# A change to a kernel

A Trainium2 kernel in raw Bass for eight cores. Each change is traced through the code before it is run; then its result is given, and at the end why.

## The inputs

From the reference program:

~~~python
kernel_name = 'mk_adaln_d1_jaxref_2048_7e5292'
~~~

The reference program's inputs, by name, type and shape, before any split over the cores:

~~~text
L0_attn_x: float32 [8, 2048, 2048]
L0_attn_Wq: float32 [2048, 2048]
L0_attn_Wk: float32 [2048, 512]
L0_attn_Wv: float32 [2048, 512]
L0_attn_Wo: float32 [2048, 2048]
L0_ffn_gate_w: float32 [2048, 6144]
L0_ffn_up_w: float32 [2048, 6144]
L0_ffn_down_w: float32 [6144, 2048]
L0_ffn_gate_scale: float32 [6144]
L0_ffn_up_scale: float32 [6144]
L0_ffn_down_scale: float32 [2048]
L0_c: float32 [8, 2048]
L0_wmod: float32 [2048, 12288]
~~~

## The kernel

This version passes the check below. Parts that the changes do not touch are left out, as marked.

~~~python
import math
from contextlib import ExitStack
import numpy as np
import concourse.bass as bass
import concourse.mybir as mybir
from concourse.bass_utils import run_bass_kernel_spmd
F32 = mybir.dt.float32
BF16 = mybir.dt.bfloat16
F8 = mybir.dt.float8e4
AF = mybir.ActivationFunctionType
ALU = mybir.AluOpType
AX = mybir.AxisListType
D = 2048
T = 2048
NK = 16
H, HK, HD = 16, 4, 128
I = 6144
NM = 48
EPS = 1e-5
QSCALE = 1.0 / math.sqrt(HD)
BIG = 1e30
SA, CA, GA_, SB, CB, GB_ = range(6)
_CACHE = {}
MODS = [(v, s) for s in range(4) for v in (SB, CB)]
MOD_STEP = [0, 1, 2, 3, 4, 5, 7, 8]
WB_SEQ = [["wv"] + [("m",) + MODS[i] for i in range(6)] + ["wq2"]
          + [("m", GA_, s) for s in range(4)],
          ["wk", "wq1"] + [("m",) + MODS[i] for i in (6, 7)] + ["wq3"]]
def attention_plan():
    plan = [[] for _ in range(262)]
    def put(tiles, first, slots):
        n = 16 * len(tiles)
        for i in range(n):
            sl = plan[first + i * slots // n]
            tile, kc = tiles[i // 16], i % 16
            if sl and sl[-1][0] == tile:
                sl[-1][2] = kc + 1
            else:
                sl.append([tile, kc, kc + 1])
    for j in range(15):
        tiles = [("q", j + 1, r) for r in range(4)]
        if j in MOD_STEP:
            tiles.append(("m",) + MODS[MOD_STEP.index(j)])
        if j == 12:
            tiles.insert(2, ("m", GA_, 0))
        if j == 13:
            tiles.insert(1, ("m", GA_, 1))
        if j == 14:
            tiles.insert(0, ("m", GA_, 2))
        put(tiles, 16 * j, 16)
    put([("m", GA_, 3)] + [("wo", t) for t in range(4)], 240, 20)
    return plan
PLAN = attention_plan()
HEAD = ([("k", tt, kh) for tt in range(2) for kh in range(4)]
        + [("v", tc) for tc in range(8, 16)]
        + [("k", tt, kh) for tt in range(2, 4) for kh in range(4)])
SA_BEHIND = {("k", 0, 3): 0, ("k", 1, 1): 1, ("k", 1, 3): 2, ("v", 9): 3,
             ("v", 11): 4, ("v", 14): 5, ("k", 2, 1): 6, ("k", 3, 1): 7}
def dense_order():
    order = [("m", CA, s) for s in range(4)]
    order += [("v", tc) for tc in range(8)]
    for tile in HEAD:
        order.append(tile)
        if tile in SA_BEHIND:
            order.append(("sa", SA_BEHIND[tile]))
    order += [("b", 0), ("b", 1)]
    order += [("q", 0, r) for r in range(4)]
    for sl in PLAN:
        order += [tile for tile, lo, hi in sl if hi == 16]
    order += [("wo", t) for t in range(4, 64)]
    return order
ORDER = dense_order()
IDX = {key: i for i, key in enumerate(ORDER)}
LN1 = [(b, dc) for b in range(4) for dc in range(16)]
LN2_WO = {w0 + i: (16 * b + 2 * i, 16 * b + 2 * i + 2)
          for b, w0 in enumerate((19, 35, 51)) for i in range(8)}
LN2_FF = {2 + i: (48 + 2 * i, 50 + 2 * i) for i in range(8)}
FF_MOD = {52: 0, 62: 1, 72: 2, 82: 3}
DN_LAG = [6 * tc // 8 for tc in range(8)]
NSL = 262
def pos(b):
    return (b + 2) % 4
def key_blocks(qc):
    return min(qc + 1, 5)
def build():
    nc = bass.Bass("TRN2", target_bir_lowering=False)
    stack = ExitStack()
    def dram(name, shape, dtype, kind):
        return nc.dram_tensor(name, shape, dtype, kind=kind).ap()
    xin = dram("x", [T, D], F32, "ExternalInput")
    wq = dram("wq", [D, H * HD], F32, "ExternalInput")
    wk = dram("wk", [D, HK * HD], F32, "ExternalInput")
    wv = dram("wv", [D, HK * HD], F32, "ExternalInput")
# ... lines 94 to 106 left out
    BASE, LIMIT = 16640, 229344
    def sb(name, shape, dtype, off):
        size = int(np.prod(shape[1:])) * mybir.dt.size(dtype)
        assert off % 32 == 0 and off + size <= LIMIT, (name, off, size)
        return nc.alloc_sbuf_tensor_at(name, shape, dtype, offset=off)
    O_S = BASE
    id_bf = sb("id_bf", [128, 128], BF16, O_S)
# ... lines 114 to 117 left out
    gsus = sb("gsus", [128, 96], F32, O_S + 1664)
    modc = sb("modc", [128, 4, 16], F32, O_S + 2048)
    bn = sb("bn", [128, 2, 24], F32, O_S + 2304)
    mv = sb("mv", [128, 32, 2], F32, O_S + 2496)
    vare = sb("vare", [128, 32], F32, O_S + 2752)
    sd = sb("sd", [128, 32], F32, O_S + 2880)
# ... lines 124 to 127 left out
    junk = sb("junk", [128, 2, 128], F32, O_S + 3232)
    bias = sb("bias", [128, 2, 4], F32, O_S + 4256)
    O_C = O_S + 4608
    csib = sb("csib", [128, 16, 128], BF16, O_C)
    wot = sb("wot", [128, 2, 512], F32, O_C)
    O_H = O_C + 4096
    h = sb("h", [128, 4, 16, 512], BF16, O_H)
    wos = sb("wos", [128, 4, 16, 512], BF16, O_H)
    fuse = sb("fuse", [128, NM, 1024], BF16, O_H)
    O_A = O_H + 65536
    at = sb("at", [128, 4, 16, 512], BF16, O_A)
    O_K = O_A + 65536
    k_fm = [sb("k_fm%d" % g, [128, T], BF16, off) for g, off in
            enumerate((O_A + 45056, O_A + 61440, O_K + 4096, O_K + 12288))]
    v_two = [sb("v_two0", [128, 2, 8192], BF16, O_A + 12288),
             sb("v_two1", [128, 2, 4096], BF16, O_K)]
    gu8 = sb("gu8", [128, 2, 2, 16, 512], F8, O_A + 32768)
    ga_b = sb("ga_b", [128, D], F32, O_K)
    gb_b = sb("gb_b", [128, D], F32, O_K)
    ds_b = sb("ds_b", [128, 4, 512], F32, O_K + 8192)
    yx = sb("yx", [128, 2, 512], F32, O_K + 8192)
    yt = sb("yt", [128, 2, 512], F32, O_K + 12288)
    O_B = O_K + 16384
    wb = sb("wb", [128, 2, 16, 512], BF16, O_B)
    x1c = [sb("x1c%d" % i, [128, D], F32, off) for i, off in
           enumerate((O_B + 16384, O_B + 24576, O_K + 8192))]
    ws = sb("ws", [128, 16, 512], BF16, O_B + 16384)
    O_Q = O_B + 32768
    q_fm = sb("q_fm", [128, 2, 4, 512], BF16, O_Q)
    s_p = sb("s_p", [128, 3, 640], BF16, O_Q + 8192)
    s_pt = sb("s_pt", [128, 2, 5, 4, 128], BF16, O_Q + 12032)
    h2st = sb("h2st", [128, 3, 512], BF16, O_Q + 16384)
    sy = sb("sy", [128, 2, 512], BF16, O_Q + 19456)
    h2b = [sb("h2b0", [128, 16, 512], BF16, O_B),
           sb("h2b1", [128, 16, 512], BF16, O_Q)]
    wa = [sb("wa%d" % i, [128, 16, 512], BF16, off) for i, off in
          enumerate((O_Q, O_H + 49152, O_H + 32768, O_K))]
    sah = sb("sah", [128, 2, 16, 256], BF16, O_Q)
    xs = [sb("xs%d" % i, [128, D], F32, O_A + 16384 * i + 4096) for i in range(2)]
    wq0 = [sb("wq0%d" % i, [128, 8, 512], BF16, O_A + 16384 * i + 4096)
           for i in range(2)]
    xh_at = [O_A + 16384 * (2 + i // 3) + 4096 * (i % 3) for i in range(6)]
    xh_at += [O_A, O_A + 16384]
    xh1 = [sb("xh1%d" % i, [128, D], BF16, xh_at[i]) for i in range(8)]
    sarep = sb("sarep", [128, 16, 128], BF16, O_A + 32768 + 4096)
    xh2 = [sb("xh2%d" % b, [128, 4, D], BF16, off) for b, off in
           enumerate((O_Q, O_A + 32768, O_A + 49152, O_A))]
    d8 = [sb("d8%d" % i, [128, 8, 512], F8, O_B + 16384 + 4096 * i)
          for i in range(4)]
    d8.append(sb("d84", [128, 8, 512], F8, O_C))
    d8 += [sb("d8%d" % i, [128, 8, 512], F8, O_A + 49152 + 4096 * (i - 5))
           for i in range(5, 8)]
    PSf = nc.alloc_psum_tensor("PSf", [128, 4096], F32)
    def bank(i, w=512):
        return PSf[:, 512 * i:512 * i + w]
    def sem(name):
        return stack.enter_context(nc.semaphore(name))
    d_c = sem("d_c")
    d_k = sem("d_k")
    d_m = sem("d_m")
    d_x = [sem("d_x%d" % i) for i in range(2)]
    d_wa = [sem("d_wa%d" % i) for i in range(4)]
    d_sah = [sem("d_sah%d" % i) for i in range(2)]
    d_wq0 = sem("d_wq0")
    d_wb = [sem("d_wb%d" % i) for i in range(2)]
    d_wo = [sem("d_wo%d" % i) for i in range(4)]
    d_ws = sem("d_ws")
    d_xr = [sem("d_xr%d" % i) for i in range(3)]
    d_x1 = [sem("d_x1%d" % i) for i in range(3)]
    d_gu = [sem("d_gu%d" % i) for i in range(2)]
    d_d8 = [sem("d_d8%d" % i) for i in range(8)]
    d_ds = sem("d_ds")
    d_hs = [sem("d_hs%d" % i) for i in range(3)]
    d_h2 = [sem("d_h2%d" % i) for i in range(2)]
    d_yx = [sem("d_yx%d" % i) for i in range(2)]
    d_y = [sem("d_y%d" % i) for i in range(2)]
# ... lines 204 to 208 left out
    ln_rs = sem("ln_rs")
    ln_xh = sem("ln_xh")
    ln_mm = sem("ln_mm")
    ln_ea = sem("ln_ea")
# ... lines 213 to 215 left out
    mod_c = sem("mod_c")
    sa_rep = sem("sa_rep")
    bias_c = sem("bias_c")
    hs_d = sem("hs_d")
    kb_d = sem("kb_d")
    kb_p = sem("kb_p")
    dt_mm = sem("dt_mm")
    dt_fr = [sem("dt_fr%d" % i) for i in range(2)]
    at_qk = sem("at_qk")
# ... lines 225 to 244 left out
    def slab(w, c0, n=512):
        return w[:, c0:c0 + n].rearrange("(c p) n -> p c n", p=128)
    def done(*tile):
        return IDX[tile] + 1
    def landed(*what):
        key = what[0] if len(what) == 1 else what
        for slot in range(2):
            if key in WB_SEQ[slot]:
                return slot, 16 * (WB_SEQ[slot].index(key) + 1)
    def x1_landed(e):
        e.wait_ge(d_x1[0], 96)
        e.wait_ge(d_x1[1], 80)
        e.wait_ge(d_x1[2], 80)
    def sync_program(e):
        e.dma_start(cvec[:, :], c_p).then_inc(d_c, 16)
        e.dma_start(gsus[:, :], gu_p).then_inc(d_c, 16)
        for n in range(16):
            if n >= 2:
                e.wait_ge(ln_xh, n - 1)
            e.dma_start(xs[n % 2][:, :],
                        xin[n * 128:(n + 1) * 128, :]).then_inc(d_x[n % 2], 16)
        def load_x(tc):
            e.dma_start(x1c[tc % 3][:, :], xin[tc * 128:(tc + 1) * 128, :]
                        ).then_inc(d_xr[tc % 3], 16)
        def store_h2(i):
            e.wait_ge(l2_ev, i + 1)
            i -= 32
            e.dma_start(h2s[:, i // 16, i % 16, :],
                        h2st[:, i % 3, :]).then_inc(d_hs[i % 3], 16)
        e.wait_ge(dt_mm, done("q", 15, 3))
        load_x(0)
        load_x(1)
        e.wait_ge(at_av, 64)
        load_x(2)
        for w in range(64):
            tc = w // 4
            if w % 4 == 3:
                e.wait_ge(wo_x1, w + 1)
                e.dma_start(x1s[tc * 128:(tc + 1) * 128, :],
                            x1c[tc % 3][:, :]).then_inc(d_x1[tc % 3], 16)
                if 1 <= tc and tc + 2 < 16:
                    e.wait_ge(d_x1[(tc - 1) % 3], 16 * ((tc - 1) // 3 + 1))
                    e.wait_ge(ln_xh, 16 + tc)
                    load_x(tc + 2)
            if w in LN2_WO:
# ... lines 290 to 294 left out
        x1_landed(e)
        e.wait_ge(ln_xh, 32)
        for s in range(4):
            e.dma_start(ds_b[:, s, :], ds_p[:, s * 512:(s + 1) * 512]
# ... lines 299 to 307 left out
            def load_yx(t):
                g = 32 * f + t
                s, tok = t // 8, f * 1024 + t % 8 * 128
                if g >= 2:
                    e.wait_ge(dn_y, g - 1)
                e.dma_start(yx[:, g % 2, :],
                            x1s[tok:tok + 128, s * 512:(s + 1) * 512]
                            ).then_inc(d_yx[g % 2], 16)
# ... lines 316 to 327 left out
    def gpsimd_program(e):
        e.dma_start(id_bf[:, :], ident).then_inc(d_k, 16)
        e.dma_start(s_mask[:, :, :], mask).then_inc(d_m, 16)
        def load_ca(s):
            e.dma_start(wa[s][:, :, :], slab(wmod, CA * D + s * 512)
                        ).then_inc(d_wa[s], 16)
        def load_sa(i):
            if i < 2:
                e.wait_ge(dt_mm, done("m", CA, 0))
            else:
                e.wait_ge(dt_mm, done("sa", i - 2))
            e.dma_start(sah[:, i % 2, :, :], slab(wmod, SA * D + i * 256, 256)
                        ).then_inc(d_sah[i % 2], 16)
        def load_wb(slot, w, c0):
            e.dma_start(wb[:, slot, :, :], slab(w, c0)).then_inc(d_wb[slot], 16)
        def load_mod(v, s):
            load_wb(landed("m", v, s)[0], wmod, v * D + s * 512)
        for s in range(4):
            load_ca(s)
        load_wb(0, wv, 0)
        load_wb(1, wk, 0)
        for i in range(5):
            load_sa(i)
        e.wait_ge(ln_xh, 16)
        for i in range(2):
            e.dma_start(wq0[i][:, :, :], wq[1024 * i:1024 * (i + 1), 0:512]
                        .rearrange("(c p) n -> p c n", p=128)).then_inc(d_wq0, 16)
        for i in range(5, 8):
            load_sa(i)
        e.wait_ge(bias_c, 2)
        load_mod(*MODS[0])
        load_wb(1, wq, 512)
        for g in range(1, 4):
            e.tensor_scalar(k_fm[g][:, :], k_fm[g][:, :], bias[:, 1, g:g + 1], None,
                            ALU.add).then_inc(kb_p, 1)
        for i in range(1, 3):
            e.wait_ge(dt_mm, done("m", *MODS[i - 1]))
            load_mod(*MODS[i])
        for i in range(3, 6):
            e.wait_ge(dt_mm, done("m", *MODS[i - 1]))
            load_mod(*MODS[i])
        e.wait_ge(dt_mm, done("m", *MODS[5]))
        load_wb(0, wq, 1024)
        e.wait_ge(dt_mm, done("q", 7, 3))
        load_mod(*MODS[6])
        e.wait_ge(dt_mm, done("m", *MODS[6]))
        load_mod(*MODS[7])
        e.wait_ge(dt_mm, done("m", *MODS[7]))
        load_wb(1, wq, 1536)
        for s in range(4):
            if s == 0:
                e.wait_ge(dt_mm, done("q", 11, 3))
            else:
                e.wait_ge(dt_mm, done("m", GA_, s - 1))
            load_mod(GA_, s)
            e.wait_ge(dt_mm, done("q", 12 + s, 3))
            e.dma_start(wos[:, s, :, :], slab(wo, s * 512)).then_inc(d_wo[s], 16)
        def load_gu(n):
            p = n % 12
            e.dma_start(gu8[:, n % 2, 0, :, :], slab(gw, p * 512)).then_inc(
                d_gu[n % 2], 16)
            e.dma_start(gu8[:, n % 2, 1, :, :], slab(uw, p * 512)).then_inc(
                d_gu[n % 2], 16)
        def load_d8(n):
            s, pc = n % 24 // 6, n % 6
            o = n - 8
            if o >= 0:
                if o % 6 == 5:
                    e.wait_ge(dn_mm, 8 * (o // 6 + 1))
                else:
                    e.wait_ge(dn_pc, 5 * (o // 6) + o % 6 + 1)
            e.dma_start(d8[n % 8][:, :, :],
                        dw[pc * 1024:(pc + 1) * 1024, s * 512:(s + 1) * 512]
                        .rearrange("(c p) n -> p c n", p=128)).then_inc(
                            d_d8[n % 8], 16)
        def load_gb(s):
            e.dma_start(ws[:, :, :], slab(wmod, GB_ * D + s * 512)).then_inc(d_ws, 16)
# ... lines 405 to 408 left out
        for p in range(2, 12):
            e.wait_ge(gu_mm, 8 * (p - 1))
            load_gu(p)
            if p == 6:
                x1_landed(e)
                e.wait_ge(ln_xh, 32)
                load_gb(0)
            if p in (8, 9, 10):
# ... lines 417 to 434 left out
    def tensor_program(e):
        def four(dst, chunks, dc):
            for c in range(4):
                mm = e.transpose(dst.bitcast(BF16)[:, c * 128:(c + 1) * 128],
                                 chunks[c][:, dc * 128:(dc + 1) * 128], id_bf[:, :])
            return mm
        def ln1_tile(L):
            b, dc = LN1[L]
            if dc == 0:
                e.wait_ge(ln_xh, 4 * (b + 1))
            if L >= 4:
                e.wait_ge(ln_ea if L % 2 == 0 else ln_ed, L // 2 - 1)
            k = b % 2 * 4
            four(bank(L % 4), xh1[k:k + 4], dc).then_inc(ln_mm, 1)
        def ln2_tile(i, base):
            b, dc = i // 16, i % 16
            if dc == 0:
                e.wait_ge(ln_xh, 20 + 4 * b)
            if i >= 4:
                e.wait_ge(l2_ev, i - 3)
            four(bank(base + i % 4), [xh2[b][:, c, :] for c in range(4)], dc
                 ).then_inc(l2_mm, 1)
        def dense(tile, lo=0, hi=16):
            t = IDX[tile]
            out = bank(6 + t % 2)
# ... lines 460 to 497 left out
            elif tile[0] == "k":
                tt, kh = tile[1:]
                if tile == ("k", 0, 0):
                    e.wait_ge(d_wb[1], 16)
                for kc in range(16):
                    mm = e.matmul(out, wb[:, 1, kc, kh * 128:(kh + 1) * 128],
                                  h[:, tt, kc, :],
                                  start=(kc == 0), stop=(kc == 15))
            elif tile[0] == "q":
                j, r = tile[1:]
                g, tt = j // 4, j % 4
                if lo == 0 and r == 0:
                    if j == 0:
                        e.wait_ge(d_wq0, 32)
                    if g == 0:
                        e.wait_ge(hs_d, 16 * (tt + 1))
                    elif tt == 0:
                        slot, count = landed("wq%d" % g)
                        e.wait_ge(d_wb[slot], count)
                for kc in range(lo, hi):
                    w = wq0[kc // 8][:, kc % 8, :] if g == 0 else wb[:, g % 2, kc, :]
                    mm = e.matmul(out, w[:, r * 128:(r + 1) * 128], h[:, tt, kc, :],
                                  start=(kc == 0), stop=(kc == 15))
            else:
                tc, s = tile[1] // 4, tile[1] % 4
                if lo == 0 and tc == 0:
                    e.wait_ge(d_wo[s], 16)
                if lo == 0 and s == 0:
                    e.wait_ge(at_ae, 49 + tc)
                for kc in range(lo, hi):
                    mm = e.matmul(out, at[:, pos(tc // 4), kc,
                                          tc % 4 * 128:(tc % 4 + 1) * 128],
                                  wos[:, s, kc, :],
                                  start=(kc == 0), stop=(kc == 15))
            if hi == 16:
                mm.then_inc(dt_mm, 1)
        e.wait_ge(d_k, 16)
        e.wait_ge(c_rep, 1)
        dense(("m", CA, 0))
        for s in range(1, 4):
            dense(("m", CA, s))
            for L in range(8 if s == 1 else 4):
                ln1_tile(L if s == 1 else 4 * s + L)
        for tc in range(8):
            dense(("v", tc))
            if tc < 4:
                for L in range(16 + 4 * tc, 20 + 4 * tc):
                    ln1_tile(L)
        for tile in HEAD:
            dense(tile)
            if tile in SA_BEHIND:
                dense(("sa", SA_BEHIND[tile]))
            if tile[:2] == ("k", 1):
                for L in range(32 + 4 * tile[2], 36 + 4 * tile[2]):
                    ln1_tile(L)
            if tile[0] == "v" and tile[1] < 12:
                for L in range(16 + 4 * tile[1], 20 + 4 * tile[1]):
                    ln1_tile(L)
        e.wait_ge(sa_rep, 1)
        for i in range(2):
            dense(("b", i))
        for r in range(4):
            dense(("q", 0, r))
        for m in range(NSL):
            todo = PLAN[m]
            if m < 256:
                j, r = m // 16, m % 4
                g, qc = j // 4, m // 4 % 16
                if m % 16 < 4:
                    q = IDX["q", j, r]
                    e.wait_ge(dt_fr[q % 2], q // 2 + 1)
                if m == 0:
                    e.wait_ge(kb_d, 1)
                    e.wait_ge(d_m, 16)
                    e.wait_ge(ln_ea, 32)
                    e.wait_ge(ln_ed, 32)
                elif m % 64 == 0:
                    e.wait_ge(kb_p, g)
# ... lines 576 to 582 left out
                e.matmul(PSf[:, o:o + 128 * n], ql,
                         k_fm[g][:, c0 * 128:(c0 + n) * 128],
                         start=True, stop=False, skip_group_check=True)
                if nb == 5:
                    e.matmul(PSf[:, o + 512:o + 640], ql,
                             k_fm[g][:, qc * 128:(qc + 1) * 128],
                             start=True, stop=False, skip_group_check=True)
                    e.matmul(PSf[:, o:o + 128], id_bf[:, :], s_mask[:, 0, :],
# ... lines 591 to 595 left out
            if todo:
                dense(*todo[0])
            if 2 <= m < 258:
                it = m - 2
# ... lines 600 to 608 left out
            for part in todo[1:]:
                dense(*part)
            if m >= 6 and (m - 6) % 4 == 0 and m - 6 < 256:
                k = (m - 6) // 4
                g, qc = k // 16, k % 16
# ... lines 614 to 630 left out
        for f in range(2):
# ... lines 632 to 673 left out
            for rnd in range(24 + DN_LAG[7]):
                for tc in range(8):
# ... lines 676 to 680 left out
                    if tc == 0:
                        e.wait_ge(d_d8[g % 8], 16 * (g // 8 + 1))
                    if tc == 0 and n == 0:
                        e.wait_ge(gu_fu, 96 * (f + 1))
                        e.wait_ge(gb_ok, 4)
                    q = 8 * (4 * f + s) + tc
                    if pc == 0 and q >= 8:
                        e.wait_ge(dn_ev, q - 7)
                    for mi in range(8):
# ... lines 690 to 698 left out
    def vector_program(e):
        own = [0]
        def mark(ins):
            own[0] += 1
            ins.then_inc(dv, 1)
        def settle():
            e.wait_ge(dv, own[0])
        def spread(n):
            settle()
            mark(e.bn_aggr(mv[:, n, :], bn[:, n % 2, :]))
            settle()
            e.tensor_scalar(vare[:, n:n + 1], mv[:, n, 1:2], EPS, None,
                            ALU.add).then_inc(ln_var, 1)
        def stats(n, tile):
            for i in range(4):
                mark(e.bn_stats(bn[:, n % 2, 6 * i:6 * i + 6],
                                tile[:, 512 * i:512 * (i + 1)]))
            spread(n)
        def inverse(n):
            e.wait_ge(ln_sd, n + 1)
            mark(e.reciprocal(rstd[:, n:n + 1], sd[:, n:n + 1]))
            settle()
        def ln1_chunk(n):
            if n < 16:
                e.wait_ge(d_x[n % 2], 16 * (n // 2 + 1))
                stats(n, xs[n % 2])
        def ln1_normal(n):
            inverse(n)
            if n in (8, 12):
                e.wait_ge(ln_mm, 16 if n == 8 else 32)
            e.tensor_scalar(xh1[n % 8][:, :], xs[n % 2][:, :], mv[:, n, 0:1],
                            rstd[:, n:n + 1], ALU.subtract,
                            ALU.mult).then_inc(ln_xh, 1)
        def ln1_evict(L):
            b, dc = LN1[L]
            e.wait_ge(ln_mm, L + 1)
            e.tensor_scalar(h[:, b, dc, :], bank(L % 4).bitcast(BF16)[:, 0:512],
                            modc[:, 1, dc:dc + 1], None, ALU.mult
                            ).then_inc(ln_ed, 1)
        def diagonals(t, dst, n):
            e.wait_ge(dt_mm, t + 1)
            eye = id_bf[:, :].unsqueeze(1).broadcast_to([128, 2, 128])
            for i in range(n // 2):
                settle()
                mark(e.tensor_tensor(
                    junk[:, :, :], bank(6 + t % 2)[:, i * 256:(i + 1) * 256]
                    .rearrange("p (a b) -> p a b", a=2), eye, ALU.mult))
                settle()
                ins = e.tensor_reduce(dst[:, 2 * i:2 * i + 2], junk[:, :, :], AX.X,
                                      ALU.add)
                if i < n // 2 - 1:
                    mark(ins)
            ins.then_inc(dt_fr[t % 2], 1)
            e.wait_ge(dt_fr[t % 2], t // 2 + 1)
        def mod_columns(t, v, s):
            row = {SA: 0, CA: 1, SB: 2, CB: 3}[v]
            dst = modc[:, row, 4 * s:4 * s + 4]
            diagonals(t, dst, 4)
            if v in (CA, CB):
                e.tensor_scalar(dst, dst, 1.0, None, ALU.add).then_inc(mod_c, 1)
        def replicate(dst, src, sig):
            for kc in range(16):
                ins = e.tensor_scalar(dst[:, kc, :], id_bf[:, :], 0.0,
                                      src[:, kc:kc + 1], ALU.mult, ALU.add)
            ins.then_inc(sig, 1)
        e.wait_ge(c_sil, 1)
        e.wait_ge(d_c, 32)
        e.wait_ge(d_k, 16)
        replicate(csib, csil, c_rep)
        ln1_chunk(0)
        for n in range(4):
            ln1_chunk(n + 1)
            ln1_normal(n)
        for s in range(2):
            mod_columns(IDX["m", CA, s], CA, s)
        e.wait_ge(mod_c, 2)
        for L in range(1, 8, 2):
            ln1_evict(L)
        for n in range(4, 8):
            ln1_chunk(n + 1)
            ln1_normal(n)
        for s in range(2, 4):
            mod_columns(IDX["m", CA, s], CA, s)
            e.wait_ge(mod_c, 1 + s)
            for L in range(4 * s + 1, 4 * s + 4, 2):
                ln1_evict(L)
        for L in range(17, 32, 2):
            ln1_evict(L)
        for n in range(8, 16):
            ln1_chunk(n + 1)
            ln1_normal(n)
        def sa_columns(i):
            diagonals(IDX["sa", i], modc[:, 0, 2 * i:2 * i + 2], 2)
        for tile in HEAD:
            if tile in SA_BEHIND:
                sa_columns(SA_BEHIND[tile])
            if tile[:2] == ("k", 1):
                for L in range(33 + 4 * tile[2], 36 + 4 * tile[2], 2):
                    ln1_evict(L)
            if tile[0] == "v" and tile[1] < 12:
                for L in range(17 + 4 * tile[1], 20 + 4 * tile[1], 2):
                    ln1_evict(L)
        replicate(sarep, modc[:, 0, :], sa_rep)
        def shift(b, dc):
            e.tensor_scalar(h[:, b, dc, :], h[:, b, dc, :], modc[:, 0, dc:dc + 1],
                            None, ALU.add).then_inc(hs_d, 1)
        for dc in range(16):
            shift(0, dc)
        for i in range(2):
            diagonals(IDX["b", i], bias[:, i, :], 4)
            e.sem_inc(bias_c, 1)
        e.tensor_scalar(k_fm[0][:, :], k_fm[0][:, :], bias[:, 1, 0:1], None,
                        ALU.add).then_inc(kb_d, 1)
        def q_evict(j, r):
            t = IDX["q", j, r]
            e.wait_ge(dt_mm, t + 1)
            e.tensor_scalar(q_fm[:, j % 2, r, :], bank(6 + t % 2), -QSCALE, None,
                            ALU.mult).then_inc(dt_fr[t % 2], 1)
        def gate_row(dst, src, sg):
            settle()
            mark(e.tensor_scalar(sg, src, 0.0, 2.0, ALU.is_ge, ALU.mult))
            settle()
            return e.scalar_tensor_tensor(dst, sg, 1.0, src, ALU.subtract, ALU.mult)
        def ga_evict(t, s):
            e.wait_ge(dt_mm, t + 1)
            dst = ga_b[:, s * 512:(s + 1) * 512]
            for half in range(2):
                part = dst[:, 256 * half:256 * (half + 1)]
# ... lines 827 to 832 left out
                else:
                    ins.then_inc(dt_fr[t % 2], 1)
                    e.wait_ge(dt_fr[t % 2], t // 2 + 1)
                mark(e.tensor_scalar(part, part, 0.25, None, ALU.max))
                settle()
                ins = e.scalar_tensor_tensor(part, sg, 1.0, part, ALU.subtract,
# ... lines 839 to 843 left out
        def wo_evict(w):
# ... lines 845 to 847 left out
            if w < 4:
                e.wait_ge(ga_ok, s + 1)
            e.wait_ge(dt_mm, t + 1)
            e.tensor_tensor(wot[:, w % 2, :], bank(6 + t % 2),
                            ga_b[:, s * 512:(s + 1) * 512],
                            ALU.mult).then_inc(dt_fr[t % 2], 1)
            e.wait_ge(dt_fr[t % 2], t // 2 + 1)
            if s == 0:
                e.wait_ge(d_xr[tc % 3], 16 * (tc // 3 + 1))
            e.tensor_tensor(x1, wot[:, w % 2, :], x1, ALU.add).then_inc(wo_x1, 1)
            e.wait_ge(wo_x1, w + 1)
            mark(e.bn_stats(bn[:, tc % 2, 6 * s:6 * s + 6], x1))
            if s == 3:
                spread(16 + tc)
        def ln2_scale(n):
            inverse(n)
            e.tensor_scalar(nmr[:, n:n + 1], mv[:, n, 0:1], rstd[:, n:n + 1], -1.0,
                            ALU.mult, ALU.mult).then_inc(ln_rs, 1)
        for r in range(4):
            for dc in range(4 * r, 4 * r + 4):
                shift(1, dc)
            q_evict(0, r)
        for m in range(NSL):
            if m < 32:
                shift(2 + m // 16, m % 16)
            if m < 256:
                w = 128 * key_blocks(m // 4 % 16)
                e.wait_ge(at_qk, m + 1)
                e.tensor_reduce(negmax[:, m % 2:m % 2 + 1],
                                PSf[:, m % 2 * 1024:m % 2 * 1024 + w], AX.X,
                                ALU.min).then_inc(at_mx, 1)
            if 1 <= m < 257:
                it = m - 1
                w = 128 * key_blocks(it // 4 % 16)
                e.wait_ge(at_ex, it + 1)
                mark(e.reciprocal(rsum[:, it % 2:it % 2 + 1],
                                  esum[:, it % 2:it % 2 + 1]))
                settle()
                e.tensor_scalar(s_p[:, it % 3, 0:w], s_p[:, it % 3, 0:w],
                                rsum[:, it % 2:it % 2 + 1], None,
                                ALU.mult).then_inc(at_nm, 1)
            if m >= 7 and (m - 7) % 4 == 0 and m - 7 < 256:
                k = (m - 7) // 4
                g, qc = k // 16, k % 16
                e.wait_ge(at_av, k + 1)
                e.tensor_scalar(
                    at[:, pos(qc // 4), 4 * g:4 * g + 4,
                       qc % 4 * 128:(qc % 4 + 1) * 128],
                    bank(5).rearrange("p (a b) -> p a b", a=4),
                    bias[:, 0, g:g + 1], None, ALU.add).then_inc(at_ae, 1)
            for tile, lo, hi in PLAN[m]:
                if hi < 16:
                    continue
                if tile[0] == "q":
                    q_evict(*tile[1:])
                elif tile[0] == "wo":
                    wo_evict(tile[1])
# ... lines 905 to 912 left out
        ln2_scale(31)
        replicate(csib, csil, c_rep2)
        for f in range(2):
            for u in range(96):
                g = 96 * f + u
                m, tt = u // 8 * 4 + u % 8 // 2, u % 2
                e.wait_ge(gu_si, g + 1)
                e.wait_ge(gu_mm, g + 1)
                e.scalar_tensor_tensor(
                    fuse[:, m, tt * 512:(tt + 1) * 512], bank(g % 2 * 2 + 1),
                    gsus[:, 48 + m:49 + m], sy[:, g % 2, :],
                    ALU.mult, ALU.mult).then_inc(gu_fu, 1)
                if f == 0 and u in FF_MOD:
                    s = FF_MOD[u]
                    dst = gb_b[:, s * 512:(s + 1) * 512]
# ... lines 928 to 937 left out
            for t in range(32):
# ... lines 939 to 948 left out
                e.tensor_tensor(yt[:, g % 2, :], yt[:, g % 2, :], yx[:, g % 2, :],
                                ALU.add).then_inc(dn_y, 1)
    def scalar_program(e):
        def root(n):
            e.wait_ge(ln_var, n + 1)
            e.sqrt(sd[:, n:n + 1], vare[:, n:n + 1]).then_inc(ln_sd, 1)
        def ln1_evict(L):
            b, dc = LN1[L]
            e.wait_ge(ln_mm, L + 1)
            e.activation(h[:, b, dc, :], bank(L % 4).bitcast(BF16)[:, 0:512],
                         AF.Identity, bias=0.0,
                         scale=modc[:, 1, dc:dc + 1]).then_inc(ln_ea, 1)
        def ln2_normal(n):
            e.wait_ge(ln_rs, n - 15)
            e.activation(xh2[n // 4 - 4][:, n % 4, :], x1c[(n - 16) % 3][:, :],
                         AF.Identity, bias=nmr[:, n:n + 1],
                         scale=rstd[:, n:n + 1]).then_inc(ln_xh, 1)
        def ln2_evict(i, base):
            b, dc = i // 16, i % 16
# ... lines 968 to 975 left out
            e.activation(dst, bank(base + i % 4).bitcast(BF16)[:, 0:512],
                         AF.Identity, bias=modc[:, 2, dc:dc + 1],
                         scale=modc[:, 3, dc:dc + 1]).then_inc(l2_ev, 1)
        def v_evict(tc):
            t = IDX["v", tc]
            e.wait_ge(dt_mm, t + 1)
            for i in range(2):
                ins = e.copy(v_two[i][:, :, tc * 128:(tc + 1) * 128],
                             bank(6 + t % 2)[:, i * 256:(i + 1) * 256]
                             .rearrange("p (a b) -> p a b", a=2))
            ins.then_inc(dt_fr[t % 2], 1)
        def k_evict(tt, kh):
            t = IDX["k", tt, kh]
            e.wait_ge(dt_mm, t + 1)
            e.copy(k_fm[kh][:, tt * 512:(tt + 1) * 512],
                   bank(6 + t % 2)).then_inc(dt_fr[t % 2], 1)
        e.wait_ge(d_c, 32)
        e.activation(csil[:, :], cvec[:, :], AF.Silu, bias=0.0,
                     scale=1.0).then_inc(c_sil, 1)
        for n in range(4):
            root(n)
        e.wait_ge(mod_c, 2)
        for L in range(0, 8, 2):
            ln1_evict(L)
        for n in range(4, 8):
            root(n)
        for s in range(2, 4):
            e.wait_ge(mod_c, 1 + s)
            for L in range(4 * s, 4 * s + 4, 2):
                ln1_evict(L)
        for tc in range(8):
            v_evict(tc)
            if tc < 4:
                ln1_evict(16 + 4 * tc)
                ln1_evict(18 + 4 * tc)
            if tc % 2 == 0:
                root(8 + tc // 2)
        for tile in HEAD:
            if tile[0] == "v":
                v_evict(tile[1])
                if tile[1] < 12:
                    ln1_evict(16 + 4 * tile[1])
                    ln1_evict(18 + 4 * tile[1])
                continue
            k_evict(*tile[1:])
            if tile[1] == 0:
                root(12 + tile[2])
            if tile[1] == 1:
                ln1_evict(32 + 4 * tile[2])
                ln1_evict(34 + 4 * tile[2])
        for m in range(258):
            if m >= 2:
                it = m - 2
                quad = it // 4
                nb = key_blocks(quad % 16)
                e.wait_ge(at_tr, it + 1)
                if it % 4 == 0 and quad >= 2:
                    e.wait_ge(at_av, quad - 1)
                e.copy(s_pt[:, quad % 2, 0:nb, it % 4, :],
                       bank(4).bitcast(BF16)[:, 0:128 * nb].rearrange(
                           "p (a b) -> p a b", a=nb)).then_inc(at_te, 1)
            if m < 256:
# ... lines 1038 to 1041 left out
                e.activation(s_p[:, m % 3, 0:w],
                             PSf[:, m % 2 * 1024:m % 2 * 1024 + w],
                             AF.Exp, bias=negmax[:, m % 2:m % 2 + 1],
                             scale=-1.0,
                             accum_out=esum[:, m % 2:m % 2 + 1]).then_inc(at_ex, 1)
        e.wait_ge(at_av, 64)
        for w in range(3, 64):
            if w % 4 == 3:
                root(16 + w // 4)
            if w % 4 == 1 and w >= 5:
                ln2_normal(15 + w // 4)
            if w in LN2_WO:
# ... lines 1054 to 1056 left out
        for f in range(2):
            for u in range(96):
# ... lines 1059 to 1061 left out
                if g >= 2:
                    e.wait_ge(gu_fu, g - 1)
                e.activation(sy[:, g % 2, :], bank(g % 2 * 2), AF.Silu, bias=0.0,
                             scale=gsus[:, m:m + 1]).then_inc(gu_si, 1)
                if f == 0 and u in LN2_FF:
                    for i in range(*LN2_FF[u]):
                        ln2_evict(i, 4)
# ... lines 1069 to 1076 left out
def _host_consts():
    i = np.arange(128)[:, None]
    j = np.arange(128)[None, :]
    mask = np.zeros((128, 2, 128), np.float32)
    mask[:, 0, :] = np.where(j > i, 0.0, BIG)
    mask[:, 1, :] = np.where(j <= i, 0.0, BIG)
    return mask, np.eye(128, dtype=np.float32)
# ... lines 1084 to 1116 left out
~~~

## The check

Each version is built for the chip and then run in the instruction-level simulator with its race detector on. The run must end, and the outputs must be finite and agree with the reference within bounds. A version can fail by a data race, a semaphore race, a deadlock, NaN or inf, wrong values, a read of memory that it has not written, or a refusal by the build. The simulator fills memory that was never written with NaN and refuses most reads of bytes that still belong to an earlier tile. The race detector takes semaphore waits and drains, with what follows from them, as order. Queue order serves between TensorE's matmuls and transposes, except in the row-tile case below; on another engine it does not order a compute instruction's write after an earlier compute instruction's read, whatever the distance. It also counts as data races, when nothing orders them, two engines on one PSUM bank and 32-partition quadrant, reads included; two matmuls from different row tiles of one tiling mode into one bank and quadrant; and two Pool instructions in which different Q7 cores both read or both write the same 16 partitions, the cores being counted from each operand's start partition. A wait on an engine's compute instruction covers its earlier compute instructions. Most reads of SBUF or PSUM bytes last written under another tensor's name are refused, padding included.

## Change 1, to the kernel above

~~~diff
--- before.py
+++ after.py
@@ -51,20 +51,19 @@
     put([("m", GA_, 3)] + [("wo", t) for t in range(4)], 240, 20)
     return plan
 PLAN = attention_plan()
-HEAD = ([("k", tt, kh) for tt in range(2) for kh in range(4)]
+HEAD = ([("v", tc) for tc in range(8)]
+        + [("k", tt, kh) for tt in range(2) for kh in range(4)]
         + [("v", tc) for tc in range(8, 16)]
         + [("k", tt, kh) for tt in range(2, 4) for kh in range(4)])
-SA_BEHIND = {("k", 0, 3): 0, ("k", 1, 1): 1, ("k", 1, 3): 2, ("v", 9): 3,
-             ("v", 11): 4, ("v", 14): 5, ("k", 2, 1): 6, ("k", 3, 1): 7}
+SA_BEHIND = {("v", 7): 0, ("k", 0, 3): 1, ("k", 1, 3): 2, ("v", 10): 3,
+             ("v", 13): 4, ("k", 2, 0): 5, ("k", 2, 3): 6, ("k", 3, 1): 7}
 def dense_order():
     order = [("m", CA, s) for s in range(4)]
-    order += [("v", tc) for tc in range(8)]
     for tile in HEAD:
         order.append(tile)
         if tile in SA_BEHIND:
             order.append(("sa", SA_BEHIND[tile]))
-    order += [("b", 0), ("b", 1)]
-    order += [("q", 0, r) for r in range(4)]
+    order += [("q", 0, 0), ("q", 0, 1), ("b", 1), ("q", 0, 2), ("b", 0), ("q", 0, 3)]
     for sl in PLAN:
         order += [tile for tile, lo, hi in sl if hi == 16]
     order += [("wo", t) for t in range(4, 64)]
@@ -161,9 +160,10 @@
     h2b = [sb("h2b0", [128, 16, 512], BF16, O_B),
            sb("h2b1", [128, 16, 512], BF16, O_Q)]
     wa = [sb("wa%d" % i, [128, 16, 512], BF16, off) for i, off in
-          enumerate((O_Q, O_H + 49152, O_H + 32768, O_K))]
+          enumerate((O_Q, O_H + 16384, O_H + 32768, O_K))]
     sah = sb("sah", [128, 2, 16, 256], BF16, O_Q)
-    xs = [sb("xs%d" % i, [128, D], F32, O_A + 16384 * i + 4096) for i in range(2)]
+    xs = [sb("xs%d" % i, [128, D], F32, off) for i, off in
+          enumerate((O_A + 4096, O_A + 20480, O_H + 49152, O_H + 57344))]
     wq0 = [sb("wq0%d" % i, [128, 8, 512], BF16, O_A + 16384 * i + 4096)
            for i in range(2)]
     xh_at = [O_A + 16384 * (2 + i // 3) + 4096 * (i % 3) for i in range(6)]
@@ -185,7 +185,7 @@
     d_c = sem("d_c")
     d_k = sem("d_k")
     d_m = sem("d_m")
-    d_x = [sem("d_x%d" % i) for i in range(2)]
+    d_x = [sem("d_x%d" % i) for i in range(4)]
     d_wa = [sem("d_wa%d" % i) for i in range(4)]
     d_sah = [sem("d_sah%d" % i) for i in range(2)]
     d_wq0 = sem("d_wq0")
@@ -259,10 +259,10 @@
         e.dma_start(cvec[:, :], c_p).then_inc(d_c, 16)
         e.dma_start(gsus[:, :], gu_p).then_inc(d_c, 16)
         for n in range(16):
-            if n >= 2:
-                e.wait_ge(ln_xh, n - 1)
-            e.dma_start(xs[n % 2][:, :],
-                        xin[n * 128:(n + 1) * 128, :]).then_inc(d_x[n % 2], 16)
+            if n >= 4:
+                e.wait_ge(ln_xh, n - 3)
+            e.dma_start(xs[n % 4][:, :],
+                        xin[n * 128:(n + 1) * 128, :]).then_inc(d_x[n % 4], 16)
         def load_x(tc):
             e.dma_start(x1c[tc % 3][:, :], xin[tc * 128:(tc + 1) * 128, :]
                         ).then_inc(d_xr[tc % 3], 16)
@@ -345,6 +345,7 @@
         for s in range(4):
             load_ca(s)
         load_wb(0, wv, 0)
+        e.wait_ge(d_x[3], 32)
         load_wb(1, wk, 0)
         for i in range(5):
             load_sa(i)
@@ -354,9 +355,11 @@
                         .rearrange("(c p) n -> p c n", p=128)).then_inc(d_wq0, 16)
         for i in range(5, 8):
             load_sa(i)
+        e.wait_ge(dt_mm, done("b", 1))
+        load_wb(1, wq, 512)
+        e.wait_ge(dt_mm, done("b", 0))
+        load_mod(*MODS[0])
         e.wait_ge(bias_c, 2)
-        load_mod(*MODS[0])
-        load_wb(1, wq, 512)
         for g in range(1, 4):
             e.tensor_scalar(k_fm[g][:, :], k_fm[g][:, :], bias[:, 1, g:g + 1], None,
                             ALU.add).then_inc(kb_p, 1)
@@ -538,11 +541,6 @@
             dense(("m", CA, s))
             for L in range(8 if s == 1 else 4):
                 ln1_tile(L if s == 1 else 4 * s + L)
-        for tc in range(8):
-            dense(("v", tc))
-            if tc < 4:
-                for L in range(16 + 4 * tc, 20 + 4 * tc):
-                    ln1_tile(L)
         for tile in HEAD:
             dense(tile)
             if tile in SA_BEHIND:
@@ -550,14 +548,19 @@
             if tile[:2] == ("k", 1):
                 for L in range(32 + 4 * tile[2], 36 + 4 * tile[2]):
                     ln1_tile(L)
-            if tile[0] == "v" and tile[1] < 12:
+            if tile[0] == "v" and tile[1] < 4:
                 for L in range(16 + 4 * tile[1], 20 + 4 * tile[1]):
                     ln1_tile(L)
+            if tile[0] == "v" and 8 <= tile[1] < 12:
+                for L in range(16 + 4 * tile[1], 20 + 4 * tile[1]):
+                    ln1_tile(L)
+        dense(("q", 0, 0))
+        dense(("q", 0, 1))
         e.wait_ge(sa_rep, 1)
-        for i in range(2):
-            dense(("b", i))
-        for r in range(4):
-            dense(("q", 0, r))
+        dense(("b", 1))
+        dense(("q", 0, 2))
+        dense(("b", 0))
+        dense(("q", 0, 3))
         for m in range(NSL):
             todo = PLAN[m]
             if m < 256:
@@ -719,14 +722,13 @@
             mark(e.reciprocal(rstd[:, n:n + 1], sd[:, n:n + 1]))
             settle()
         def ln1_chunk(n):
-            if n < 16:
-                e.wait_ge(d_x[n % 2], 16 * (n // 2 + 1))
-                stats(n, xs[n % 2])
+            e.wait_ge(d_x[n % 4], 16 * (n // 4 + 1))
+            stats(n, xs[n % 4])
         def ln1_normal(n):
             inverse(n)
             if n in (8, 12):
                 e.wait_ge(ln_mm, 16 if n == 8 else 32)
-            e.tensor_scalar(xh1[n % 8][:, :], xs[n % 2][:, :], mv[:, n, 0:1],
+            e.tensor_scalar(xh1[n % 8][:, :], xs[n % 4][:, :], mv[:, n, 0:1],
                             rstd[:, n:n + 1], ALU.subtract,
                             ALU.mult).then_inc(ln_xh, 1)
         def ln1_evict(L):
@@ -765,18 +767,19 @@
         e.wait_ge(d_c, 32)
         e.wait_ge(d_k, 16)
         replicate(csib, csil, c_rep)
-        ln1_chunk(0)
-        for n in range(4):
-            ln1_chunk(n + 1)
-            ln1_normal(n)
+        def ln1_block(b):
+            ln1_chunk(4 * b)
+            for n in range(4 * b, 4 * b + 4):
+                if n % 4 < 3:
+                    ln1_chunk(n + 1)
+                ln1_normal(n)
+        ln1_block(0)
         for s in range(2):
             mod_columns(IDX["m", CA, s], CA, s)
         e.wait_ge(mod_c, 2)
         for L in range(1, 8, 2):
             ln1_evict(L)
-        for n in range(4, 8):
-            ln1_chunk(n + 1)
-            ln1_normal(n)
+        ln1_block(1)
         for s in range(2, 4):
             mod_columns(IDX["m", CA, s], CA, s)
             e.wait_ge(mod_c, 1 + s)
@@ -784,31 +787,29 @@
                 ln1_evict(L)
         for L in range(17, 32, 2):
             ln1_evict(L)
-        for n in range(8, 16):
-            ln1_chunk(n + 1)
-            ln1_normal(n)
+        ln1_block(2)
         def sa_columns(i):
             diagonals(IDX["sa", i], modc[:, 0, 2 * i:2 * i + 2], 2)
         for tile in HEAD:
             if tile in SA_BEHIND:
                 sa_columns(SA_BEHIND[tile])
+            if tile == ("v", 7):
+                ln1_block(3)
             if tile[:2] == ("k", 1):
                 for L in range(33 + 4 * tile[2], 36 + 4 * tile[2], 2):
                     ln1_evict(L)
-            if tile[0] == "v" and tile[1] < 12:
+            if tile[0] == "v" and 8 <= tile[1] < 12:
                 for L in range(17 + 4 * tile[1], 20 + 4 * tile[1], 2):
                     ln1_evict(L)
-        replicate(sarep, modc[:, 0, :], sa_rep)
         def shift(b, dc):
             e.tensor_scalar(h[:, b, dc, :], h[:, b, dc, :], modc[:, 0, dc:dc + 1],
                             None, ALU.add).then_inc(hs_d, 1)
         for dc in range(16):
             shift(0, dc)
-        for i in range(2):
+        replicate(sarep, modc[:, 0, :], sa_rep)
+        def bias_columns(i):
             diagonals(IDX["b", i], bias[:, i, :], 4)
             e.sem_inc(bias_c, 1)
-        e.tensor_scalar(k_fm[0][:, :], k_fm[0][:, :], bias[:, 1, 0:1], None,
-                        ALU.add).then_inc(kb_d, 1)
         def q_evict(j, r):
             t = IDX["q", j, r]
             e.wait_ge(dt_mm, t + 1)
@@ -864,9 +865,15 @@
             e.tensor_scalar(nmr[:, n:n + 1], mv[:, n, 0:1], rstd[:, n:n + 1], -1.0,
                             ALU.mult, ALU.mult).then_inc(ln_rs, 1)
         for r in range(4):
+            q_evict(0, r)
             for dc in range(4 * r, 4 * r + 4):
                 shift(1, dc)
-            q_evict(0, r)
+            if r == 1:
+                bias_columns(1)
+                e.tensor_scalar(k_fm[0][:, :], k_fm[0][:, :], bias[:, 1, 0:1], None,
+                                ALU.add).then_inc(kb_d, 1)
+            if r == 2:
+                bias_columns(0)
         for m in range(NSL):
             if m < 32:
                 shift(2 + m // 16, m % 16)
@@ -1003,19 +1010,15 @@
             e.wait_ge(mod_c, 1 + s)
             for L in range(4 * s, 4 * s + 4, 2):
                 ln1_evict(L)
-        for tc in range(8):
-            v_evict(tc)
-            if tc < 4:
-                ln1_evict(16 + 4 * tc)
-                ln1_evict(18 + 4 * tc)
-            if tc % 2 == 0:
-                root(8 + tc // 2)
         for tile in HEAD:
             if tile[0] == "v":
-                v_evict(tile[1])
-                if tile[1] < 12:
-                    ln1_evict(16 + 4 * tile[1])
-                    ln1_evict(18 + 4 * tile[1])
+                tc = tile[1]
+                v_evict(tc)
+                if tc < 4 or 8 <= tc < 12:
+                    ln1_evict(16 + 4 * tc)
+                    ln1_evict(18 + 4 * tc)
+                if 4 <= tc < 8:
+                    root(4 + tc)
                 continue
             k_evict(*tile[1:])
             if tile[1] == 0:
~~~

### Trace

1. The hunks in order.
- HEAD, SA_BEHIND and dense_order: v0..7 move into HEAD, the sa tiles move, and the tail becomes q00, q01, b1, q02, b0, q03.
- wa[1] moves to O_H+16384. xs becomes four buffers, two of them at O_H+49152 and O_H+57344.
- d_x grows to four, and the x load loop uses depth 4.
- gpsimd: a wait on d_x[3] before wk, and new dt_mm waits before the wq1 load and load_mod(MODS[0]).
- tensor: v0..7 run through HEAD, and the q/b order changes.
- vector: ln1_block, sa_columns and the shift, replicate and bias order.
- scalar: v_evict and root placement.

2. Indices t. m CA are 0..3, v0..7 are 4..11, sa0 12, k00..k03 13..16, sa1 17, k10..k13 18..21, sa2 22, v8..v10 23..25, sa3 26, v11..13 27..29, sa4 30, v14,15 31,32, k20 33, sa5 34, k21..23 35..37, sa6 38, k30,31 39,40, sa7 41, k32,33 42,43. Then q00 44, q01 45, b1 46, q02 47, b0 48, q03 49. The first PLAN tile is still 50, so later parities are unchanged. The tensor program emits the same sequence: `dense(tile)` then sa, then q00, q01, b1, q02, b0, q03.

3. wa[1] now lies in h block 1 (O_H+16384..32768). Who writes there next? ln1_evict L=16..31, and tile 16 is issued after v0, behind m CA 1. The evictors wait `ln_mm, L + 1`, which covers the earlier PE work. During s=1..3 only L=0..15 run (block 0). No overlap in time.

4. xs2 and xs3 end at O_H+65536, filling h block 3 exactly. Block 3 is written by L=48..63. Tile 48 waits `ln_xh, 4 * (b + 1)` = 16, so all sixteen stats and normals have read xs; both evictors then wait on ln_mm. That chain also orders vector's own writes after its reads. Each h byte is rewritten under h before v12 and k3x need it; dense's v branch is left out, but its order relative to the ln1 tiles is unchanged, as is the v-before-k order per block.

5. The load loop. n=0..3 load freely. n=4 waits ln_xh 1 (normal 0, same slot), n=7 waits 4, n=15 waits 12. Vector waits `16 * (n // 4 + 1)`: n=7 gives 32, n=15 gives 64. One semaphore per slot, with the second load in a slot behind the first's consumer, meets what the Trainium skill asks of in-flight DMA semaphores. wq0 reuses xs0 and xs1 bytes only after `ln_xh, 16`.

6. Can `e.wait_ge(d_x[3], 32)` on gpsimd close a cycle? It needs load 7, hence ln_xh 4, hence block 0 on vector and roots 0..3. Those need id_bf, cvec and x, none queued behind this wait. The ca and wv loads come earlier. wk is wanted first at t=13 and sah at t=12. No cycle.

7. Sah loads. load_sa(2), (3), (4) wait for sa0, sa1 and sa2 (t=12, 17, 22). Then ln_xh 16, wq0, and load 5 after sa3 (t=26), 6 after sa4, 7 after sa5. Does ln_xh 16 need anything later than sa2? Block 3 on vector starts after sa_columns(0), before sa_columns(1), so it does not.

8. Roots against vector. Block 0 uses roots 0..3. Vector then does CA columns 0,1 and evicts 1..7, while scalar evicts 0..6 and then waits in root(4) for ln_var 5, which block 1's chunk 4 gives.
Block 2: vector finishes L=17..31, then chunk 8; scalar runs root(8) after v4 (t=8), root(11) after v7 (t=11). PE itself waits directly for nothing from vector beyond block 1 evicts in that stretch.
Block 3: root(12) follows k00 (t=13), root(15) follows k03 (t=16). t=14 needs dt_fr[0] for sa0, given before block 3. t=16 needs t=14, a scalar evict. The next dependence on vector is t=19 on sa1, after block 3. No cycle.

9. Overwrites of xh1. Block 2 waits `ln_mm` 16 and block 3 waits 32, set by tiles 0..15 and 16..31, which PE issued by v3. bn slots n%2: `spread` settles after bn_aggr before the slot is reused, also across block ends where no chunk is prefetched.

10. ln1 tiles and evicts. v0..3 give 16..31, k10..13 give 32..47, v8..11 give 48..63. Vector's odd evicts 17..31 stand before block 2, and its HEAD test `8 <= tile[1] < 12` keeps them from repeating. Scalar does the evens for both ranges. For k13 both PE and vector take sa2 before L=44..47; for v10 both take sa3 before L=56..59. Orders agree.

11. Tail on PE. q00 waits wq0 and hs_d 16; vector does shift(0) before replicating. Shift(0) comes after sa7 (dt_mm 42); block 0 readers v0..3 and k0x are long complete, and k32, k33 read block 3. t=44 and 45 need only scalar's k32, k33. b1 (t=46) needs sa_rep and q_evict(0,0). q02 (47) needs q_evict(0,1); b0 (48) needs bias_columns(1); q03 (49) needs q_evict(0,2). Vector's loop gives q00, q01, b1, q02, b0, q03. They match.

12. Is sarep safe over xh1[1]? Its last readers are L=32..47, ahead of dt_mm 42. Is shift(1) safe against readers of h block 1? v4..7 and k1x are earlier than t=42, and q tiles of j=0 read block 0. Both are ordered.

13. Vector's kb on k_fm[0] follows b1, and PE had waited on dt_fr through t=43 before b1, so every scalar k copy precedes it. `diagonals` ends with a wait on its own dt_fr, so bias[:, 1] is visible; kb_d still gates m=0. gpsimd's adds wait `bias_c, 2`, raised after both columns.

14. Slot reuse in wb. wq1 (slot 1) waits done b1 = 47, MODS[0] (slot 0) waits done b0 = 49. The b branch of dense is left out; bias[:, 1] is added to k_fm and bias[:, 0] to the attention output, which fits wk in slot 1 and wv in slot 0. Counts from `landed` stay 32. The first q tile of the plan waits hs_d 32, all issued before vector's m loop.

15. dt_fr increments now alternate differently between scalar and vector, yet each dense tile follows the previous eviction of its bank, so each parity climbs in one order. Waits at m=0..3 want dt_fr[0] 23, dt_fr[1] 23, 24 and 25, matching t=44, 45, 47, 49.

16. Weighed together, no fault stands. The riskiest access is x landing in h block 3 through xs2 and xs3; tile 48's `ln_xh` 16 closes it. The remaining risk is the left-out dense waits for v, sa and b. A pass is forecast.

Verdict before the run: it passes the check (chance of passing: 88 in 100).

### Result

The version passed the check. It also gave the right result on a Trainium2 chip.

## Why change 1 passed

A near version deadlocked:

~~~text
DeadlockException: Deadlock detected!
simulate(): machine quiescent with 5 timeline(s) still parked — deadlock:
  Core 0: PE waits for ACT, ACT waits for DVE, DVE waits for PE.
  Core 0: PE is stuck at I-1057 (EventSemaphore, just before kernel.py:441): ln_ea (Sem155) is 10 and must be >= 11. ACT I-21789 (Activation, kernel.py:965) would add 1, but comes 6 instructions after I-21783, where ACT is stuck; 21 more instructions would add to it.
[cut]
~~~

From that version to this one:

~~~diff
--- before.py
+++ after.py
@@ -1018,12 +1018,10 @@
                     ln1_evict(16 + 4 * tc)
                     ln1_evict(18 + 4 * tc)
-                if tc < 4:
-                    root(8 + tc)
-                if tc == 6:
-                    root(12)
+                if 4 <= tc < 8:
+                    root(4 + tc)
                 continue
             k_evict(*tile[1:])
-            if tile[1] == 0 and tile[2] < 3:
-                root(13 + tile[2])
+            if tile[1] == 0:
+                root(12 + tile[2])
             if tile[1] == 1:
                 ln1_evict(32 + 4 * tile[2])
~~~

The change puts `ln1_block(2)` on the vector engine behind `for L in range(17, 32, 2)`, so `root(8)` cannot run until all of block 1's odd evictions are done. Those need PE's tiles up to L=31, and PE needs scalar's even evictions. `if 4 <= tc < 8:` keeps this open: `root(8)` follows v4, after scalar has evicted 16 to 30.

The near version ran `root(8 + tc)` at `tc < 4`, so `root(8)` came after v0. The message fits that:
- `ln_ea` is 10: eight evens of block 0 plus L=16 and 18.
- PE waits for 11, which is tile L=24 (24 // 2 - 1), behind v2.
- I-21789, L=20's eviction, comes 6 instructions after the stuck I-21783. From `root(8)`'s wait that is sqrt, v1's wait, two copies, a wait and the activation.
- The message says that DVE waits for PE. By the code that is at L=25, which needs `ln_mm` 26 while PE stops before tile 24 with `ln_mm` at 24, so chunk 8 never raises `ln_var` to 9.

The rule comes from the code and the message: each queue runs in order, and no wait may stand ahead of the work that leads to its own increment. The `root(12)` move differs as well, but that line was never reached.

The trace in hindsight. Step 8 decided it: it set `root(8)` after v4 against vector's L=17..31. It left out the half that matters, that scalar's evens 16 to 30 precede `root(8)`; step 10 only lists them.

Step 8 is false in "The next dependence on vector is t=19 on sa1". Tiles L=32..35 follow k10 at t=18 and already wait for `ln_xh` 12 and `ln_ed` 15 and 16. Block 2 and the evictions through L=31 supply those before block 3, so no cycle follows.

Step 16 called the x landing in h block 3 riskiest; the near run failed over root placement instead. Steps 4 and 14 rested partly on dense's left-out v and b branches, doubts the pass settles.

To carry over. When a change reorders one engine's blocks and moves another engine's waits on them, list for each moved wait what its producer still has queued first, and check that the waiting engine has already issued what that work needs.
